# Transformer layer: rotary causal attention followed by a ternary-weight gated feed-forward

A Trainium2 kernel in raw Bass for eight cores, and a series of changes to it. Each change is traced through the code, then its result is given.

The host code gives each of eight batch items its own input map, and one program is recorded as five instruction queues, `pe`, `act`, `dve`, `pool` and `sp`. Each `Lane.do` returns a semaphore count as a token, later calls name the tokens they wait for, and `need` drops a wait that the lane has already made. The attention loop runs over `steps`: `scores` and the exponential run three steps ahead of `attend`, with five `E` slots, two `AV` banks and one `SU` bank for the row sums. The projections of later head pairs wait in `fill` and are popped between steps, while `later` and `tick` postpone recording of the rotary work, the normalisation and the stores by a number of ticks. The normalised heads go through DRAM to `aot` for the output projection, whose later tiles are projected inside the feed-forward loop over sixteen row tiles.

## The inputs

The reference program's inputs, by name, type and shape, before any split over the cores:

~~~text
L0_attn_x: float32 [8, 2048, 1024]
L0_attn_w_qkv: float32 [1024, 3072]
L0_attn_w_out: float32 [1024, 1024]
L0_ffn_w_gate: float32 [4096, 1024]
L0_ffn_w_up: float32 [4096, 1024]
L0_ffn_w_down: float32 [1024, 4096]
~~~

## The kernel

This version passes the check below. Parts that the changes do not touch are left out, as marked.

~~~python
import contextlib
import numpy as np
import ml_dtypes
import concourse.bass as bass
import concourse.mybir as mybir
from concourse.bass_utils import run_bass_kernel_spmd
F32 = mybir.dt.float32
F16 = mybir.dt.float16
BF16 = mybir.dt.bfloat16
FP8 = mybir.dt.float8e4
AF = mybir.ActivationFunctionType
ALU = mybir.AluOpType
AXX = mybir.AxisListType.X
S = 2048
D = 1024
H = 16
DH = 64
NP = 8
INNER = 4096
NT = 16
NW = INNER * D
CSTAB = 25.0
UN = 2048
INV2PI = float(np.float32(1.0 / (2.0 * np.pi)))
TPI_HI = float(np.float32(2.0 * np.pi))
TPI_LO = float(np.float32(2.0 * np.pi - np.float64(np.float32(2.0 * np.pi))))
PI_CL = float(np.nextafter(np.float32(np.pi), np.float32(0.0)))
# ... lines 28 to 30 left out
CONST_VALS = [0.0, -CSTAB, 1e-5, RND16, -RND16]
NCST = 16
SB0 = 16512
SBEND = 229368
class Lane:
    def __init__(self, sem, embed):
        self.sem = sem
        self.embed = embed
        self.n = 0
        self.q = []
        self.seen = {}
    def need(self, after):
        want = []
        for tok in after:
            if tok is None:
                continue
            sem, val = tok
            if self.seen.get(sem.name, 0) >= val:
                continue
            self.seen[sem.name] = val
            want = [w for w in want if w[0].name != sem.name] + [tok]
        return want
    def do(self, fn, *after):
        self.n += 1
        self.q.append((fn, self.need(after), self.sem, 1))
        return (self.sem, self.n)
    def quiet(self, fn, *after):
        self.q.append((fn, self.need(after), None, 0))
    def dma(self, slot, out, in_, *after):
        slot.n += 16
        self.q.append((lambda e: e.dma_start(out=out, in_=in_),
                       self.need(after), slot.sem, 16))
        return (slot.sem, slot.n)
    def turn(self, slot, out, in_, *after):
        slot.n += 16
        self.q.append((lambda e: e.dma_start_transpose(out=out, in_=in_),
                       self.need(after), slot.sem, 16))
        return (slot.sem, slot.n)
    def emit(self, eng):
        for fn, want, sem, k in self.q:
            last = None
            if self.embed and want:
                last = want[-1]
                want = want[:-1]
# ... lines 75 to 81 left out
class Slot:
    def __init__(self, sem):
        self.sem = sem
        self.n = 0
    def tok(self):
        return (self.sem, self.n)
def build_program():
    nc = bass.Bass("TRN2", target_bir_lowering=False)
    d_x = nc.dram_tensor("x", [S, D], F32, kind="ExternalInput").ap()
    d_xu = nc.dram_tensor("xu", [8, 128, UN], F32, kind="ExternalInput").ap()
    d_wqk = nc.dram_tensor("wqk", [8, 128, UN], F32, kind="ExternalInput").ap()
    d_wv = nc.dram_tensor("wv", [4, 128, UN], F32, kind="ExternalInput").ap()
    d_wo = nc.dram_tensor("wo", [4, 128, UN], F32, kind="ExternalInput").ap()
    d_wg = nc.dram_tensor("wg", [16, 128, UN], F32, kind="ExternalInput").ap()
    d_wu = nc.dram_tensor("wu", [16, 128, UN], F32, kind="ExternalInput").ap()
    d_wd = nc.dram_tensor("wd", [16, 128, UN], F32, kind="ExternalInput").ap()
    d_cst = nc.dram_tensor("cst", [128, NCST], F32, kind="ExternalInput").ap()
    d_pos = nc.dram_tensor("pos", [128, 512], F32, kind="ExternalInput").ap()
    d_ones = nc.dram_tensor("ones", [128, 128], F32, kind="ExternalInput").ap()
    d_out = nc.dram_tensor("out", [S, D], F32, kind="ExternalOutput").ap()
    d_tern = [nc.dram_tensor(f"tern{m}", [128, 16 * UN], FP8, kind="Internal").ap()
              for m in range(2)]
    d_aor = nc.dram_tensor("aor", [NP, 128, S], BF16, kind="Internal").ap()
    d_hq = nc.dram_tensor("hqs", [NT, 128, INNER], F16, kind="Internal").ap()
    d_y1 = nc.dram_tensor("y1s", [NT, 128, D], F32, kind="Internal").ap()
    d_tab = nc.dram_tensor("tab", [3, 32, S], BF16, kind="Internal").ap()
    es = contextlib.ExitStack()
    with es:
        def sem(name):
            return es.enter_context(nc.semaphore(name))
        pe = Lane(sem("pe"), False)
        act = Lane(sem("act"), True)
        dve = Lane(sem("dve"), True)
        pool = Lane(sem("pool"), True)
        sp = Lane(sem("sp"), False)
        def slots(name, n):
            return [Slot(sem(f"{name}{i}")) for i in range(n)]
        place = {"n": 0}
        def at(name, off, shape, dt):
            place["n"] += 1
            size = int(np.prod(shape[1:])) * mybir.dt.size(dt)
            assert SB0 + off + size <= SBEND, (off, shape)
            t = nc.alloc_sbuf_tensor_at(f"{name}_{place['n']}", [shape[0], int(np.prod(shape[1:]))],
                                        dt, offset=SB0 + off)
            v = t[:]
            if len(shape) == 3:
                v = v.rearrange("p (a b) -> p a b", a=shape[1])
            if len(shape) == 4:
                v = v.rearrange("p (a b c) -> p a b c", a=shape[1], b=shape[2])
            return v
        K = 1024
        cst = at("cst", 0, [128, NCST], F32)
        ones = at("ones", 320, [128, 128], F32)
        part = at("part", 832, [128, 3, 16], F32)
        wsc = at("wsc", 1024, [128, 16], F32)
        tiny = at("tiny", 1088, [128, 64], F32)
        dsc = at("dsc", 64, [128, NT], F32)
        st2 = at("st2", 128, [128, 40], F32)
        st = at("st", 1344, [128, 180], F32)
        onesb = at("onesb", 2080, [128, 64], BF16)
        O = 2208
        o_xT = O
        o_V = o_xT + 32 * K
        o_QK = o_V + 32 * K
        o_cs = o_QK + 24 * K
        o_E = o_cs + 8 * K
        o_LR = o_E + 10 * K
        o_ao = o_LR + 8 * K
        o_wqk = o_ao + 2 * K
        o_swp = o_wqk + 8 * K
        o_pb = o_swp + 8 * K
        o_ring = o_pb + 16 * K
        xT = at("xT", o_xT, [128, 8, S], BF16)
        V = at("V", o_V, [128, NT, H * DH], BF16)
        QK = [[at("QK", o_QK + (2 * b + w) * 4 * K, [128, S], BF16) for w in range(2)] for b in range(3)]
        cosT = at("cosT", o_cs, [128, S], BF16)
        sinT = at("sinT", o_cs + 4 * K, [128, S], BF16)
        E = [at("E", o_E + i * 2 * K, [128, 2, 512], BF16) for i in range(5)]
        Lb = [at("Lb", o_LR + i * 2 * K, [128, 512], F32) for i in range(2)]
        Rb = [at("Rb", o_LR + (2 + i) * 2 * K, [128, 512], F32) for i in range(2)]
        ao = [at("ao", o_ao + i * K, [128, 512], BF16) for i in range(2)]
        wqk = [at("wqk", o_wqk + i * 4 * K, [128, 8, 256], BF16) for i in range(2)]
        swp = [at("swp", o_swp + i * 4 * K, [128, S], BF16) for i in range(2)]
        wv = at("wv", o_pb, [128, 8, 1024], BF16)
        cmp_ = [at("cmp", o_pb + i * 4 * K, [128, UN], FP8) for i in range(2)]
        f8o = [at("f8o", o_pb + 8 * K + i * 2 * K, [128, UN], FP8) for i in range(4)]
        NR = 7
        ring = [at("ring", o_ring + i * 8 * K, [128, UN], F32) for i in range(NR)]
        tb = [at("tb", o_E + i * 2 * K, [128, 512], F32) for i in range(8)]
        tbb = [at("tbb", o_E + (16 + i) * K, [128, 512], BF16) for i in range(3)]
        TG = at("TG", o_xT, [128, 8, 4096], FP8)
        TD = at("TD", o_V, [128, 32, 1024], FP8)
        TU = at("TU", o_ring, [128, 8, 4096], FP8)
        wo = at("wo", o_wqk, [128, 8, 1024], BF16)
        h = at("h", o_QK, [128, 8, 512], F32)
        y2 = [at("y2", o_QK + 16 * K, [128, 1024], F32)]
        xqT = [at("xqT", o_cs + i * 2 * K, [128, 8, 128], BF16) for i in range(2)]
        sg = [at("sg", o_cs + 4 * K + i * K, [128, 512], BF16) for i in range(2)]
        hq = at("hq", o_E, [128, 8, 512], F16)
        hqT = at("hqT", o_LR, [128, 32, 128], BF16)
        y1 = [at("y1", o_pb + i * 4 * K, [128, 1024], F32) for i in range(2)]
        yr = [at("yr", o_pb + (2 + i) * 4 * K, [128, 1024], F32) for i in range(2)]
        o_tail = o_ring + 32 * K
        xt = [at("xt", o_tail + i * 8 * K, [128, 1024], F32) for i in range(2)]
        aot = [at("aot", o_tail + 4 * K + i * 8 * K, [128, 8, 128], BF16) for i in range(2)]
        xq = [at("xq", o_tail + 6 * K, [128, 1024], F16)]
        xraw = at("xraw", o_tail + 14 * K, [128, 8, 128], F16)
        hraw = at("hraw", o_tail + 16 * K, [128, 32, 128], F16)
        dstg = [at("dstg", o_tail + 16 * K, [128, UN], F32), at("dstg", o_LR, [128, UN], F32)]
        dcmp = [at("dcmp", o_QK + 16 * K + i * 2 * K, [128, UN], FP8) for i in range(2)]
        def banks(name, n=1):
            return es.enter_context(nc.psum_tensor(name, [128, n * 512], F32))[:]
        SC = [banks(f"sc_{i}", 2) for i in range(2)]
        AV = [banks(f"av_{i}") for i in range(2)]
        SU = banks("su")
        PJ = banks("pj")
        G = [SC[0][:, i * 512:(i + 1) * 512] for i in range(2)]
        U = [SC[1][:, i * 512:(i + 1) * 512] for i in range(2)]
        DN = AV
        OP = PJ
        def c_(i):
            return cst[:, i:i + 1]
        for i, v in enumerate(CONST_VALS):
            nc.const_aps.register(F32, v, c_(3 + i))
        s_c = slots("sc", 4)
        t_cst = sp.dma(s_c[0], cst, d_cst)
        t_pos = sp.dma(s_c[1], tb[0], d_pos)
        t_one = sp.dma(s_c[3], ones, d_ones)
        s_ring = slots("rg", NR)
        free = [None] * NR
        pend = []
        def load(src, i):
            t = sp.dma(s_ring[i], ring[i], src, free[i])
            pend.append((i, t))
        def take():
            return pend.pop(0)
# ... lines 218 to 221 left out
        NK = 4
# ... lines 223 to 242 left out
        def kept(u):
            return u[0] == "B" and u[2] >= 16 - NK
        def src_of(u):
            if u[0] == "qk":
                return d_wqk[u[1]]
            return wsrc[u[1]][u[2]]
# ... lines 249 to 251 left out
        def top_up(i):
            if nload["n"] < len(allsrc):
                load(allsrc[nload["n"]], i)
                nload["n"] += 1
# ... lines 256 to 271 left out
        for k, tk in ((1, b2), (0, b1), (2, a9)):
            for q in range(4):
                pool.dma(s_t[0], d_tab[k][:, q * 512:(q + 1) * 512],
                         tbb[k][q * 32:(q + 1) * 32, :], tk)
        tt = s_t[0].tok()
        for b in range(4):
            pool.dma(s_t[1], cosT[b * 32:(b + 1) * 32, :], d_tab[2], tt)
            pool.dma(s_t[1], sinT[b * 32:(b + 1) * 32, :], d_tab[0 if b % 2 else 1], tt)
        t_tab = s_t[1].tok()
        t_tabw = s_t[0].tok()
        t_onb = pool.do(lambda e: e.memset(onesb, 1.0))
        alt = {"n": 0}
        def cast(dst, i, tk, *after):
            srcap = ring[i]
            if len(dst.shape) == 3:
                srcap = srcap.rearrange("p (a b) -> p a b", a=dst.shape[1])
            alt["n"] += 1
            if alt["n"] > 7 or (alt["n"] > 2 and alt["n"] % 2 == 1):
                t = dve.do(lambda e: e.tensor_copy(dst, srcap), tk, *after)
            else:
                t = act.do(lambda e: e.activation(dst, srcap, AF.Copy), tk, *after)
            free[i] = t
            top_up(i)
            return t
# ... lines 296 to 313 left out
        pj_free = {"pj": None, "su": None}
        s_sw = slots("sw", 2)
        swp_free = [None] * 2
        qk_free = [None] * 3
        t_rope = {}
        fill = []
        def proj_group(c, w, nb, bk="pj"):
            B = PJ if bk == "pj" else SU
            out = []
            for kc in range(8):
                def one(kc=kc):
                    toks = []
                    if kc == 0:
                        while c not in t_wqk:
                            bg_item()
                        toks = [t_wqk[c], t_x[(nb, 0)], t_x[(nb, 1)], pj_free[bk]]
                    cuts = ((0, 128),) if c == 0 else ((0, 64), (64, 128))
                    for a, z in cuts:
                        fn = lambda e, a=a, z=z: e.matmul(
                            B[a:z, :], wqk[c % 2][:, kc, w * 128 + a:w * 128 + z],
                            xT[:, kc, nb * 512:(nb + 1) * 512], start=(kc == 0), stop=(kc == 7))
                        if kc == 7 and z == 128:
                            t = pe.do(fn)
                        else:
                            pe.quiet(fn, *toks)
                    if kc < 7:
                        return
                    dst = QK[c % 3][w][:, nb * 512:(nb + 1) * 512]
                    t2 = act.do(lambda e: e.activation(dst, B, AF.Copy), t, qk_free[c % 3])
                    pj_free[bk] = t2
                    if w == 0 and nb == 3:
                        wqk_free[c % 2] = t
                    if nb == 3:
                        rope(c, w, t2)
                out.append(one)
            return out
        def rope(c, w, t2):
            X, W = QK[c % 3][w], swp[w]
            def swap(bs):
                for b in bs:
                    o = b ^ 1
                    pool.dma(s_sw[w], W[b * 32:(b + 1) * 32, :], X[o * 32:(o + 1) * 32, :], t2, swp_free[w])
                if bs[0]:
                    later(11 if c else 5, lambda: finish(s_sw[w].tok()))
            def finish(ts):
                r1 = dve.do(lambda e: e.tensor_tensor(W, W, sinT, ALU.mult), ts, t_tab)
                r2 = dve.do(lambda e: e.tensor_tensor(X, X, cosT, ALU.mult))
                r3 = dve.do(lambda e: e.tensor_tensor(X, X, W, ALU.add), r1, r2)
                swp_free[w] = r3
                t_rope[(c, w)] = r3
            later(1 if c == 0 else 2, lambda: swap((0, 1)))
            later(1 if c == 0 else 3, lambda: swap((2, 3)))
        clock = {"n": 0}
        todo = []
        def later(n, fn):
            todo.append((clock["n"] + n, fn))
        def tick():
            clock["n"] += 1
            due = [f for d, f in todo if d <= clock["n"]]
            todo[:] = [(d, f) for d, f in todo if d > clock["n"]]
            for f in due:
                f()
        def flush():
            while todo:
                tick()
        def pair_proj(c):
            out = []
            for w in (1, 0):
                for nb in range(4):
                    out += proj_group(c, w, nb)
            return out
        t_part = [None] * 3
        thr_due = []
        def run_thr():
            while thr_due:
                m = thr_due.pop(0)
                if t_thr[m] is None:
                    thresholds(m)
# ... lines 392 to 400 left out
        def bg_item():
            u = seq.pop(0)
            i, tk = hold.pop((u[1], u[2])) if kept(u) else take()
            if u[0] == "qk":
# ... lines 405 to 407 left out
                free[i] = t_wqk[c]
                later(2, lambda: top_up(i))
                return
            kind, m, n = u
            if kind == "A":
                t = dve.do(lambda e: e.tensor_reduce(part[:, m, n:n + 1], ring[i], AXX, ALU.add,
                                                     apply_absolute_value=True), tk)
                t_part[m] = t
                if n >= 16 - NK and m < 2:
                    hold[(m, n)] = (i, t)
                else:
                    free[i] = t
                    later(2, lambda: top_up(i))
                if n == 15:
                    later(3, lambda: thr_due.append(m))
                return
            while t_thr[m] is None:
                if len(fill) % 8 == 0:
                    if m not in thr_due:
                        thr_due.append(m)
# ... lines 428 to 436 left out
            t2 = dve.do(lambda e: e.tensor_scalar(f8o[k4], cmp_[k], -F8_STEP, 1.0 / F8_STEP,
                                                  ALU.max, ALU.mult, saturate=False),
                        t1, f8tok[k4])
            cmp_free[k] = t2
            free[i] = t2
            slot = s_f8[k4]
            f8tok[k4] = (slot.sem, slot.n + 16)
            t_tern[m].append(f8tok[k4])
            def store():
                sp.dma(slot, d_tern[m][:, n * UN:(n + 1) * UN], f8o[k4], t2)
                top_up(i)
            later(2, store)
        def thresholds(m):
            a = dve.do(lambda e: e.tensor_reduce(tiny[:, m:m + 1], part[:, m, :], AXX, ALU.add), t_part[m])
            t = pe.do(lambda e: e.matmul(PJ[:, 0:1], ones, tiny[:, m:m + 1], start=True, stop=True),
                      a, t_one, pj_free["pj"])
            me = wsc[:, m * 4 + 2:m * 4 + 3]
            t1 = dve.do(lambda e: e.tensor_scalar(me, PJ[:, 0:1], 1.0 / NW, 1e-5, ALU.mult, ALU.max), t)
            pj_free["pj"] = t1
            t2 = dve.do(lambda e: e.reciprocal(tiny[:, 8 + m:9 + m], me), t1)
            t_thr[m] = dve.do(lambda e: e.tensor_scalar(wsc[:, m * 4:m * 4 + 1], tiny[:, 8 + m:9 + m], F8_STEP, None,
                                                        ALU.mult), t2)
        VB = [SC[i // 2][:, (i % 2) * 512:(i % 2 + 1) * 512] for i in range(4)]
        vb_free = [None] * 4
        vn = 0
        bgacc = 0.0
        t_V = {}
        for nb in range(4):
            for pb in ((0,), (1,), (2, 3), ())[nb]:
# ... lines 466 to 468 left out
            for hf in range(2):
                for tq in range(4 * nb, 4 * nb + 4):
                    b = vn % 4
                    vn += 1
                    for kc in range(8):
# ... lines 474 to 481 left out
                        else:
                            t = pe.do(fn)
                    dst = V[:, tq, hf * 512:(hf + 1) * 512]
                    sv = VB[b]
                    vb_free[b] = act.do(lambda e, dst=dst, sv=sv: e.activation(dst, sv, AF.Copy), t)
                    t_V[(tq, hf)] = vb_free[b]
                    if nb >= 1:
                        bgacc += (npre + 1) / 24.0
                        if bgacc >= 1:
                            bgacc -= 1
                            bg_item()
                    tick()
            t_wvdone["t"] = t
        SC = [t.rearrange("p (a b) -> p a b", a=2) for t in SC]
        LAG = 3
        NE = 5
        steps = [(c, j, kc) for c in range(NP) for j in range(4) for kc in range(4 * j + 3)]
        def parts_of(s):
            c, j, kc = steps[s]
            if kc == 4 * j + 2:
                return [(kc, 256, 0), (kc + 1, 384, 256)]
            lo = max(0, kc - 4 * j) * 128
            return [(kc, lo, lo)]
        nstep = len(steps)
        t_exp = {}
        t_av = {}
        t_E = {}
        av_free = [None, None]
        su_free = pj_free["su"]
        r_free = [None, None]
        s_ao = slots("ao", 2)
        ao_last = [None, None]
        ao_tok = {}
        nfill = 0.0
        for c in range(1, NP):
            fill += pair_proj(c)
        bgdone = 0.0
        bgrate = len(seq) / float(nstep - 52)
        blk = {"n": 0}
        t_lastsc = None
        def scores(s):
            c, j, kc = steps[s]
            Q, Kt = QK[c % 3]
            out = SC[s % 2]
            toks = [t_rope[(c, 0)], t_rope[(c, 1)], t_exp.get(s - 2)]
            if s < 2:
                toks += [vb_free[2 * s], vb_free[2 * s + 1]]
            ps = parts_of(s)
            for k, lo, at_ in ps:
                for hh in range(2):
                    p0 = hh * 64
                    fn = lambda e, p0=p0, hh=hh, k=k, lo=lo, at_=at_: e.matmul(
                        out[:, hh, at_:at_ + 512 - lo], Kt[p0:p0 + 64, k * 128:(k + 1) * 128],
                        Q[p0:p0 + 64, j * 512 + lo:(j + 1) * 512], start=True, stop=True)
                    if hh == 1 and k == ps[-1][0]:
                        t = pe.do(fn)
                    else:
                        pe.quiet(fn, *toks)
                        toks = []
            Et = E[s % NE]
            more = [t_av.get(s - NE)]
            if s < NE:
                more += [t_tabw]
            a, z = ps[0][2], ps[-1][2] + 512 - ps[-1][1]
            t2 = act.do(lambda e: e.activation(Et[:, :, a:z], out[:, :, a:z], AF.Exp,
                                               bias=c_(4), scale=0.125), t, *more)
            t_exp[s] = t2
            if len(ps) == 2:
                tri = Et.rearrange("p a (b q) -> p a b q", q=256)[:, :, :, 0:128]
                t2 = pool.do(lambda e: e.affine_select(tri, tri, [[0, 2], [0, 2], [1, 128]], ALU.is_ge, 0.0,
                                                       base=0, channel_multiplier=-1), t2)
            elif kc >= 4 * j:
                tri = Et[:, :, a:a + 128]
                t2 = pool.do(lambda e: e.affine_select(tri, tri, [[0, 2], [1, 128]], ALU.is_ge, 0.0,
                                                       base=0, channel_multiplier=-1), t2)
            t_E[s] = t2
            return t
        def attend(s):
            c, j, kc = steps[s]
            n = 4 * c + j
            sp_ = kc == 4 * j + 2
            todo_ = [(0, s)] if kc == 0 else [(0, s), (1, s - 1), (1, s)] if kc == 1 else [(0, s), (1, s)]
            for what, q in todo_:
                ps = parts_of(q)
                for k, lo, at_ in ps:
                    for hh in range(2):
                        dst = (AV[n % 2], SU)[what][hh * 64:(hh + 1) * 64, lo:512]
                        w = (V[:, k, (2 * c + hh) * 64:(2 * c + hh + 1) * 64], onesb)[what]
                        end = sp_ and q == s and k == ps[-1][0]
                        fn = lambda e, hh=hh, w=w, dst=dst, q=q, k=k, lo=lo, at_=at_, end=end: e.matmul(
                            dst, w, E[q % NE][:, hh, at_:at_ + 512 - lo], start=k == 0, stop=end)
                        toks = []
                        if what == 0 and hh == 0:
                            toks = [t_E[s], t_V[(k, c // 4)], t_onb]
                            if k == 0:
                                toks += [av_free[n % 2]]
                        if what == 1 and hh == 0 and k == 0:
                            toks = [su_free]
                        if what == 1 and hh == 1 and k == ps[-1][0]:
                            t_av[q] = pe.do(fn)
                        else:
                            pe.quiet(fn, *toks)
            if sp_:
                finish_block(c, j, n, t_av[s])
        def finish_block(c, j, n, t):
            nonlocal su_free
            p = n % 2
            more = [t_tabw] if n < 2 else []
            e1 = act.do(lambda e: e.activation(Lb[p], SU, AF.Ln), t, *more)
            su_free = e1
            e2 = act.do(lambda e: e.activation(Rb[p], Lb[p], AF.Exp, scale=-1.0), e1, r_free[p])
            def norm():
                o = ao[p]
                n2 = dve.do(lambda e: e.tensor_tensor(o, AV[p], Rb[p], ALU.mult), e2, ao_last[p], *more)
                r_free[p] = n2
                av_free[p] = n2
                def store():
                    ao_tok[(c, j)] = ao_last[p] = sp.dma(s_ao[p], d_aor[c][:, j * 512:(j + 1) * 512], o, n2)
                later(2, store)
            later(4 if c < NP - 1 else 2, norm)
        s_w = slots("w2", 8)
        t_w = [[None] * 4, [None] * 4]
        def load_w(m, dst, cells, q, *after):
            n = cells // 4
            t_w[m][q] = sp.dma(s_w[4 * m + q], dst[:, n * q:n * (q + 1), :],
                                 d_tern[m][:, q * 8192:(q + 1) * 8192].rearrange(
                                     "p (a b) -> p a b", a=n), *after, *t_tern[m])
        s_in = slots("in", 4)
        s_out = slots("ot", 2)
        aot_free = [None, None]
        xt_free = [None, None]
        t_in = {}
        def load_tile(t):
            p = t % 2
            a = sp.dma(s_in[p], aot[p], d_aor.rearrange("c p s -> p c s")[:, :, t * 128:(t + 1) * 128],
                      aot_free[p], *[ao_tok[(c, t // 4)] for c in range(NP)])
            b = sp.dma(s_in[2 + p], xt[p], d_x[t * 128:(t + 1) * 128, :], xt_free[p])
            t_in[t] = (a, b)
        op_free = None
        s_xr = Slot(sem("xr"))
        s_hr = slots("hr", 4)
        xraw_free = [None]
        hraw_free = [None] * 4
        t_xraw = {}
        t_hraw = {}
        g_free = [None, None]
        u_free = [None, None]
        dn_free = [None, None]
        sg_free = [None, None]
        h_free = [None] * 8
        hq_free = [None] * 8
# ... lines 633 to 642 left out
        LAGD = 4
        gmean, umean, dmean = wsc[:, 2:3], wsc[:, 6:7], wsc[:, 10:11]
        def col(t, i):
            k = (t % 5) * 36 + i
            return st[:, k:k + 1]
        def cols(t, i, n):
            k = (t % 5) * 36 + i
            return st[:, k:k + n]
# ... lines 651 to 659 left out
        def cols2(t, i, n):
            k = (t % 2) * 20 + i
            return st2[:, k:k + n]
# ... lines 663 to 665 left out
        def outproj(t, hf, cs=range(8)):
# ... lines 667 to 669 left out
            for c in cs:
                fn = lambda e, c=c: e.matmul(OP, aot[p][:, c, :], wo[:, c, hf * 512:(hf + 1) * 512],
                                             start=(c == 0), stop=(c == 7))
                if c == 0:
# ... lines 674 to 693 left out
            def rstd():
                if mode == "early":
                    a = act.do(lambda e: e.activation(col(t, 14), col(t, 13), AF.Ln, bias=c_(5)), tk1[t])
                    return act.do(lambda e: e.activation(col(t, 15), col(t, 14), AF.Exp, scale=-0.5), a)
                a = act.do(lambda e: e.activation(col(t, 14), col(t, 13), AF.Sqrt, bias=c_(5)), tk1[t])
                return dve.do(lambda e: e.reciprocal(col(t, 15), col(t, 14)), a)
            def scale(b):
                c = dve.do(lambda e: e.tensor_scalar(y, y, col(t, 12), col(t, 15), ALU.subtract, ALU.mult), b)
                t_y1s[t] = sp.dma(s_y1[t % 2], d_y1[t], y, c)
                d = dve.do(lambda e: e.tensor_reduce(col(t, 16), y, AXX, ALU.max, apply_absolute_value=True), c)
                f = dve.do(lambda e: e.tensor_scalar(col(t, 17), col(t, 16), 1e-5, 1.0 / 127.0,
                                                     ALU.max, ALU.mult), d)
                g = dve.do(lambda e: e.reciprocal(col(t, 18), col(t, 17)), f)
                dve.do(lambda e: e.tensor_tensor(col(t, 19), col(t, 17), gmean, ALU.mult))
                t_hs[t] = dve.do(lambda e: e.tensor_tensor(col(t, 20), col(t, 17), umean, ALU.mult))
                return g
            def quant(g):
                t_xq[t] = act.do(lambda e: e.activation(xq[0], y, AF.Identity, bias=c_(6), scale=col(t, 18)),
                                 g, xq_free)
                y1_free[t % 2] = [t_y1s[t], t_xq[t]]
                xturn(t)
# ... lines 715 to 725 left out
        def xturn(t):
            nonlocal xq_free
            xq_free = t_xraw[t] = sp.turn(s_xr, xraw, xq[0], t_xq[t], xraw_free[0])
        def xtrans(t):
            o = xqT[t % 2].rearrange("p a b -> p (a b)")
            t_xqT[t] = dve.do(lambda e: e.tensor_scalar(o, xraw.rearrange("p a b -> p (a b)"), -RND16, None, ALU.add),
                              t_xraw[t], xqT_free[t % 2])
            xraw_free[0] = t_xqT[t]
# ... lines 734 to 780 left out
        def hturn(t, g):
            t_hraw[g] = sp.turn(s_hr[g], hraw[:, g * 8:(g + 1) * 8, :], d_hq[t][:, g * 1024:(g + 1) * 1024],
                                t_hs_[(t, g)], hraw_free[g])
        def yload(t):
            t_yr[t] = sp.dma(s_yr[t % 2], yr[t % 2], d_y1[t], t_y1s[t], yr_free[t % 2])
        def htrans(t, g):
            o = hqT[:, g * 8:(g + 1) * 8, :].rearrange("p a b -> p (a b)")
            r = hraw[:, g * 8:(g + 1) * 8, :].rearrange("p a b -> p (a b)")
            t_hqT[g] = dve.do(lambda e: e.tensor_scalar(o, r, -RND16, None, ALU.add), t_hraw[g], t_dn.get(g))
            hraw_free[g] = t_hqT[g]
            if t + 1 < NT:
                hturn(t + 1, g)
# ... lines 793 to 817 left out
        def evac(t, banks_, tm):
            y = yr[t % 2]
            o = y2[0]
            for hf in range(2):
                sl = slice(hf * 512, (hf + 1) * 512)
                a = dve.do(lambda e, sl=sl, hf=hf: e.scalar_tensor_tensor(
                    o[:, sl], banks_[hf], dsc[:, t:t + 1], y[:, sl], ALU.mult, ALU.add),
                    tm[hf], t_yr[t], s_out[0].tok())
                bank_free[id(banks_[hf])] = a
                b = dve.do(lambda e, sl=sl, hf=hf: e.bn_stats(cols2(t, 6 * hf, 6), o[:, sl]), a)
            yr_free[t % 2] = a
            t_stat[t] = dve.do(lambda e: e.bn_aggr(cols2(t, 12, 2), cols2(t, 0, 12)), b)
        def norm2(t):
            o = y2[0]
            a = act.do(lambda e: e.activation(cols2(t, 14, 1), cols2(t, 13, 1), AF.Sqrt, bias=c_(5)), t_stat[t])
            b = dve.do(lambda e: e.reciprocal(cols2(t, 15, 1), cols2(t, 14, 1)), a)
            for hf in range(2):
                sl = slice(hf * 512, (hf + 1) * 512)
                c = dve.do(lambda e, sl=sl: e.tensor_scalar(o[:, sl], o[:, sl], cols2(t, 12, 1), cols2(t, 15, 1),
                                                            ALU.subtract, ALU.mult), b)
                sp.dma(s_out[0], d_out[t * 128:(t + 1) * 128, sl], o[:, sl], c)
# ... lines 839 to 844 left out
        def dload(i):
            t_ds[i] = sp.dma(s_ds[i % 2], dstg[i % 2], d_wd[i], ds_free[i % 2])
        def dunit(i, step):
# ... lines 848 to 855 left out
            else:
                o = TD[:, 2 * i:2 * i + 2, :].rearrange("p a b -> p (a b)")
                t_td[i] = dcmp_free[k] = dve.do(lambda e: e.tensor_scalar(o, dcmp[k], -F8_STEP, 1.0 / F8_STEP,
                                                                          ALU.max, ALU.mult, saturate=False),
                                                t_op[i], end1[0])
        stage = {"tg": 0, "tu": 0, "wo": 0, "in": 0}
        wo_in = []
        def tu(q):
            load_w(1, TU, 8, q, free[q])
        def put_wo(q):
            i, tk = wo_in[q]
            t_wo.append(dve.do(lambda e: e.tensor_copy(wo[:, 2 * q:2 * q + 2, :],
                                                       ring[i].rearrange("p (a b) -> p a b", a=2)),
                               tk, *wqk_free, *swp_free))
            free[i] = t_wo[-1]
            if i < 4:
                tu(i)
        def last_pair(s):
            nonlocal op_free, xq_free
            if not stage["tg"] and not fill:
                stage["tg"] = 1
                for q in range(4):
                    later(1 + 4 * q, lambda q=q: load_w(0, TG, 8, q, wqk_free[(NP - 1) % 2]))
            if not stage["tu"] and not seq and t_thr[2] is not None:
                stage["tu"] = 1
                wo_in.extend(take() for q in range(4))
                held = [i for i, tk in wo_in]
                for n, q in enumerate(q for q in range(4) if q not in held):
                    later(2 + 3 * n, lambda q=q: tu(q))
            if stage["tu"] and not stage["wo"] and all((NP - 1, w) in t_rope for w in range(2)):
                stage["wo"] = 1
                for q in range(4):
                    later(1 + q, lambda q=q: put_wo(q))
            if stage["wo"] and not stage["in"] and len(t_wo) == 4 and (NP - 1, 0) in ao_tok:
                stage["in"] = 1
                xt_free[:] = [free[4], free[5]]
                aot_free[:] = [free[4], free[5]]
                xq_free = free[4]
                xraw_free[0] = free[5]
# ... lines 895 to 901 left out
                for t in range(2):
                    for hf in range(2):
                        for a in range(2):
                            later(n, lambda t=t, hf=hf, a=a: outproj(t, hf, range(4 * a, 4 * a + 4)))
                            n += 1
                    if t == 0:
                        later(n, lambda: norm1(0, "early"))
                later(n + 5, lambda: xtrans(0))
                later(n + 5, lambda: norm1(1, "early"))
        skip = -1
        for s in range(nstep + LAG):
            if s < nstep:
                c, j, kc = steps[s]
                if j == 0 and kc == 0:
                    while not all((c, w) in t_rope for w in range(2)):
                        if fill and len(fill) > 64 * (NP - 1 - c):
                            fill.pop(0)()
                        tick()
                    if c > 0:
                        qk_free[(c - 1) % 3] = t_lastsc
                t_lastsc = scores(s)
                nfill += 2.7 if c == 0 else 1.78
                while fill and nfill >= 1:
                    if s == skip:
                        break
                    nfill -= 1
                    fill.pop(0)()
                    if len(fill) % 8 == 0:
                        skip = s + 1
                        break
                if len(fill) % 8 == 0:
                    run_thr()
            if s >= LAG:
                attend(s - LAG)
            tick()
            if c >= NP - 2:
                last_pair(s)
            bgdone += bgrate
            while seq and bgdone >= 1:
                bgdone -= 1
                bg_item()
        end1 = [(pe.sem, pe.n), (act.sem, act.n)]
        flush()
        assert 0 in t_xqT and 1 in t_xq
        ds_free[1] = r_free[1]
        g_free[:] = [t_exp[nstep - 2]] * 2
# ... lines 948 to 951 left out
        for t in range(NT + LAGD):
            td = t - LAGD
            if t < NT:
# ... lines 955 to 960 left out
                for n in range(8):
                    if 0 < t <= LAGD and n in (1, 2, 3):
                        hquant(t - 1, [n])
                    gateup(t, n)
                    if parts and n < 2:
                        parts.pop(0)()
                    if t < LAGD:
                        dunit(4 * t + n // 2, n % 2)
                    if n == 1 and t + 2 < NT:
                        outproj(t + 2, 1)
                    if td >= 0 and n % 2 == 0:
                        htrans(td, n // 2)
                    if n == 3 and td >= 1:
                        norm2(td - 1)
                    if n == 5 and t + 1 < NT:
                        xtrans(t + 1)
                    if n == 7 and t + 2 < NT:
                        norm1(t + 2, "apart" if t < LAGD else "whole")
                if t == LAGD - 1:
# ... lines 980 to 989 left out
            else:
                B = DN if (t - NT) % 2 else G
# ... lines 992 to 1004 left out
        def _(e):
            sp.emit(e)
            for sl in s_out:
                if sl.n:
                    e.wait_ge(sl.sem, sl.n)
        @block.tensor
        def _(e):
            pe.emit(e)
        @block.scalar
        def _(e):
            act.emit(e)
        @block.vector
        def _(e):
            dve.emit(e)
        @block.gpsimd
        def _(e):
            pool.emit(e)
    return nc
def _units(w, cols):
    kk, nn = w.shape
    per = UN // cols
    a = w.reshape(kk // 128 // per, per, 128, nn // cols, cols)
    a = a.transpose(3, 0, 2, 1, 4).reshape(-1, 128, UN)
    return np.ascontiguousarray(a)
def kernel(L0_attn_x, L0_attn_w_qkv, L0_attn_w_out, L0_ffn_w_gate, L0_ffn_w_up,
           L0_ffn_w_down):
    x = np.ascontiguousarray(np.asarray(L0_attn_x, dtype=np.float32))
    wqkv = np.asarray(L0_attn_w_qkv, dtype=np.float32)
    wout = np.asarray(L0_attn_w_out, dtype=np.float32)
    wgT = np.asarray(L0_ffn_w_gate, dtype=np.float32).T
    wuT = np.asarray(L0_ffn_w_up, dtype=np.float32).T
    wdT = np.asarray(L0_ffn_w_down, dtype=np.float32).T
    q = wqkv[:, 0:1024].reshape(8, 128, 8, 128)
    k = wqkv[:, 1024:2048].reshape(8, 128, 8, 128)
    qk = np.stack([q, k], axis=3)
    wqk_u = np.ascontiguousarray(qk.transpose(2, 1, 0, 3, 4).reshape(8, 128, UN))
    wv_u = _units(wqkv[:, 2048:3072], 512)
    wo_u = _units(wout, 1024)
    wg_u = _units(wgT, 512)
    wu_u = _units(wuT, 512)
    wd_u = _units(wdT, 1024)
    if64 = 1.0 / (10000.0 ** (np.arange(0, DH, 2, dtype=np.float64) / DH))
    fr = np.tile(if64, 4)
    hi = fr.astype(np.float32)
    lo = (fr - hi.astype(np.float64)).astype(np.float32)
    cst = np.zeros((128, NCST), dtype=np.float32)
    cst[:, 0] = hi
    cst[:, 1] = lo
    for i, v in enumerate(CONST_VALS):
        cst[:, 3 + i] = v
    pos = np.repeat(np.arange(S, dtype=np.float32).reshape(4, 512), 32, axis=0)
    ones = np.ones((128, 128), dtype=np.float32)
    nc = build_program()
    in_maps = []
    for b in range(8):
        in_maps.append({
            "x": np.ascontiguousarray(x[b]), "xu": _units(x[b].T, 512),
            "wqk": wqk_u, "wv": wv_u, "wo": wo_u, "wg": wg_u, "wu": wu_u, "wd": wd_u,
            "cst": cst, "pos": np.ascontiguousarray(pos), "ones": ones,
        })
# ... lines 1065 to 1067 left out
~~~

## The check

Each version is built for the chip and then run in the instruction-level simulator with its race detector on. The run must end, and the outputs must be finite and agree with the reference within bounds. A version can fail by a data race (a PSUM bank conflict among them), a semaphore race, a deadlock, NaN or inf, wrong values, a read of memory that it has not written, or a refusal by the build. The simulator fills memory that was never written with NaN and refuses most reads of bytes that still belong to an earlier tile.

## Change 1, to the kernel above

~~~diff
--- before.py
+++ after.py
@@ -339,7 +339,10 @@
                     if kc < 7:
                         return
                     dst = QK[c % 3][w][:, nb * 512:(nb + 1) * 512]
-                    t2 = act.do(lambda e: e.activation(dst, B, AF.Copy), t, qk_free[c % 3])
+                    if c == 0:
+                        t2 = act.do(lambda e: e.activation(dst, B, AF.Copy), t, qk_free[c % 3])
+                    else:
+                        t2 = dve.do(lambda e: e.tensor_copy(dst, B), t, qk_free[c % 3])
                     pj_free[bk] = t2
                     if w == 0 and nb == 3:
                         wqk_free[c % 2] = t
@@ -354,7 +357,7 @@
                     o = b ^ 1
                     pool.dma(s_sw[w], W[b * 32:(b + 1) * 32, :], X[o * 32:(o + 1) * 32, :], t2, swp_free[w])
                 if bs[0]:
-                    later(11 if c else 5, lambda: finish(s_sw[w].tok()))
+                    later(15 if c else 5, lambda: finish(s_sw[w].tok()))
             def finish(ts):
                 r1 = dve.do(lambda e: e.tensor_tensor(W, W, sinT, ALU.mult), ts, t_tab)
                 r2 = dve.do(lambda e: e.tensor_tensor(X, X, cosT, ALU.mult))
~~~

For pairs after the first, the change moves the copy of `PJ` into `QK` from `act` to `dve`, and it delays `finish` from 11 to 15 ticks. Two things are to be checked: whether `finish` reads `X` and `W` only after the `dve` copies and the `s_sw` transfers have landed, and whether `finish` records `swp_free[w]` before the next pair's `swap` on the same `w` reads it.

For `c > 0`, `proj_group` records one `dve` copy per `nb`, and the last one's token `t2` goes to `rope`. Every `dve.do` adds one to the same semaphore, so `t2` needs all four copies complete. The two `swap` calls queue four transfers behind `t2`, each adding 16 to `s_sw[w]`, and `finish` takes the token after both. The Trainium skill, "VectorE: DVE Perf Modes", states that queue order alone does not make a Vector read after a write safe. Here `r1` waits on `ts`, which already implies the copies, and `r2` stands behind that wait; `r3` waits on `r1` and `r2`.

The second `swap` is recorded 3 ticks after `rope`, and `finish` 15 after that, 18 in all. The same `w` returns after 64 `fill` items. At 2.7 per step, with one step skipped after each group of 8, a group takes three steps, so 64 items take 24 steps; at 1.78 they take longer. Each step ticks at least once, so the next `swap` comes 26 or more ticks after the old `rope`, when `swp_free[w] = r3` is already set.

Verdict: it passes the check.

Result: the version passed the check.

## Change 2, on top of change 1

~~~diff
--- before.py
+++ after.py
@@ -601,7 +601,7 @@
                 def store():
                     ao_tok[(c, j)] = ao_last[p] = sp.dma(s_ao[p], d_aor[c][:, j * 512:(j + 1) * 512], o, n2)
                 later(2, store)
-            later(4 if c < NP - 1 else 2, norm)
+            later(6 if c < NP - 1 else 2, norm)
         s_w = slots("w2", 8)
         t_w = [[None] * 4, [None] * 4]
         def load_w(m, dst, cells, q, *after):
@@ -923,7 +923,7 @@
                     if c > 0:
                         qk_free[(c - 1) % 3] = t_lastsc
                 t_lastsc = scores(s)
-                nfill += 2.7 if c == 0 else 1.78
+                nfill += 3.0 if c == 0 else 1.78
                 while fill and nfill >= 1:
                     if s == skip:
                         break
~~~

The change delays `norm` from 4 to 6 ticks for all pairs but the last, and it raises the first pair's `nfill` step to 3.0. Two things are to be checked: whether each `QK` buffer's `qk_free` is recorded before the projection that refills it, and whether `norm` records `av_free[p]` before `attend` opens the next block on the same `AV` bank.

`qk_free[0]` is first set at step 36, where pair 1 starts, before that step pops any item. Pair 3 is the first to refill `QK[0]`, and its first copy is `fill` item 136. The first pair's 36 steps supply 36 × 3.0 = 108 items, so the token is recorded in time.

`finish_block` for block 3 (`c = 0`, `j = 3`, `p = 1`) runs in some step e. With a delay of 6, `norm` runs in the tick that ends step e+5. Block 4 has `j = 0` and takes three steps, so `attend` opens block 5 on `AV[1]` in step e+4 and adds its second key block in e+5, both before that tick. At e+4 `av_free[1]` still holds block 1's token.

The `pe` writes of block 5 therefore do not wait for block 3's `norm`. That `tensor_tensor` waits on `e2`, which follows block 3's matmuls and none of block 5's. `dve` reads `AV[1]` with `pe` writing the same bank and quadrants, which the Trainium skill, "PSUM — Partial Sum Buffer", lists as a collision.

Verdict: it fails with a data race.

Result: the version failed with a data race.

~~~text
PsumBankConflict: PSUM bank conflict (core 0): DVE READ(av_1) and the earlier PE WRITE(av_1) both use PSUM bank 5, partitions 0-31, and nothing orders them: the earlier instruction is PE instruction #838 and engine DVE is only synchronized with PE instructions through #833. Two engines may not access one 2048-byte PSUM bank within the same 32-partition quadrant at the same time, reads included and whether or not their bytes overlap (here partitions 0-63 on PE and 0-127 on DVE): the bank is one single-ported RAM per partition and the hardware does not arbitrate. On trn2 the NEFF runs to completion and NRT reports TRAINIUM_NC_ERROR_TYPE_PSUM_COLLISION (NRT_EXEC_COMPLETED_WITH_ERR, code 1004), a colliding read can return corrupted data and a colliding Activation or DVE write is mostly dropped; measured for every pairing of a PE write, an Activation read or write and a DVE read or write in one block, clean across quadrants and across banks. Order the two with a semaphore wait, or put them on different banks. (neuron-cc's scheduler fences such pairs, in a pass concourse does not run; Tile serializes the accesses to each PSUM bank.)
[cut]
~~~

## Change 3, to the kernel above

~~~diff
--- before.py
+++ after.py
@@ -138,7 +138,7 @@
         dsc = at("dsc", 64, [128, NT], F32)
         st2 = at("st2", 128, [128, 40], F32)
         st = at("st", 1344, [128, 180], F32)
-        onesb = at("onesb", 2080, [128, 64], BF16)
+        onesb = at("onesb", 2080, [128, 32], BF16)
         O = 2208
         o_xT = O
         o_V = o_xT + 32 * K
@@ -156,9 +156,10 @@
         QK = [[at("QK", o_QK + (2 * b + w) * 4 * K, [128, S], BF16) for w in range(2)] for b in range(3)]
         cosT = at("cosT", o_cs, [128, S], BF16)
         sinT = at("sinT", o_cs + 4 * K, [128, S], BF16)
-        E = [at("E", o_E + i * 2 * K, [128, 2, 512], BF16) for i in range(5)]
-        Lb = [at("Lb", o_LR + i * 2 * K, [128, 512], F32) for i in range(2)]
-        Rb = [at("Rb", o_LR + (2 + i) * 2 * K, [128, 512], F32) for i in range(2)]
+        EZ = at("E", o_E, [128, 6, 1024], BF16)
+        E = [EZ[:, i, :].rearrange("p (a b) -> p a b", a=2) for i in range(5)]
+        Lb = [at("Lb", o_E + (12 + i) * K, [128, 256], F32) for i in range(2)]
+        Rb = [at("Rb", o_E + (14 + i) * K, [128, 256], F32) for i in range(2)]
         ao = [at("ao", o_ao + i * K, [128, 512], BF16) for i in range(2)]
         wqk = [at("wqk", o_wqk + i * 4 * K, [128, 8, 256], BF16) for i in range(2)]
         swp = [at("swp", o_swp + i * 4 * K, [128, S], BF16) for i in range(2)]
@@ -503,6 +504,7 @@
             lo = max(0, kc - 4 * j) * 128
             return [(kc, lo, lo)]
         nstep = len(steps)
+        t_zero = pool.do(lambda e: e.memset(EZ[:, 5, :], 0.0), t_tabw, t_tab)
         t_exp = {}
         t_av = {}
         t_E = {}
@@ -564,20 +566,41 @@
             for what, q in todo_:
                 ps = parts_of(q)
                 for k, lo, at_ in ps:
-                    for hh in range(2):
-                        dst = (AV[n % 2], SU)[what][hh * 64:(hh + 1) * 64, lo:512]
-                        w = (V[:, k, (2 * c + hh) * 64:(2 * c + hh + 1) * 64], onesb)[what]
-                        end = sp_ and q == s and k == ps[-1][0]
-                        fn = lambda e, hh=hh, w=w, dst=dst, q=q, k=k, lo=lo, at_=at_, end=end: e.matmul(
-                            dst, w, E[q % NE][:, hh, at_:at_ + 512 - lo], start=k == 0, stop=end)
+                    strips = []
+                    for d in (range(2) if what == 0 else (0,)):
+                        for par in range(2):
+                            bs = [b for b in (par, par + 2) if b * 128 >= lo]
+                            strips += [(d, par, hh, bs) for hh in range(2) if bs]
+                    for i, (d, par, hh, bs) in enumerate(strips):
+                        r = 32 * (2 * par + hh)
+                        O = AV[n % 2][r:r + 32, d * 256:(d + 1) * 256] if what == 0 else SU[r:r + 32, 0:256]
+                        src_ = E[q % NE][:, hh, :]
+                        if len(bs) == 2:
+                            O = O.rearrange("p (b i) -> p b i", b=2)
+                            src_ = src_.rearrange("p (b o i) -> p b o i", b=2, o=2)[:, :, par, :]
+                            assert at_ == lo
+                        else:
+                            O = O[:, 128 * (bs[0] // 2):128 * (bs[0] // 2) + 128]
+                            a = bs[0] * 128 - lo + at_
+                            src_ = src_[:, a:a + 128]
+                        if k == 0 and what == 0 and d == 0:
+                            z = q % NE
+                            O = AV[n % 2][r:r + 32, :].rearrange("p (d b i) -> p d b i", d=2, b=2)
+                            src_ = EZ[:, z:6:5 - z, hh * 512:(hh + 1) * 512].rearrange(
+                                "p d (b o i) -> p d b o i", b=2, o=2)[:, :, :, par, :]
+                        v = (2 * c + hh) * 64 + d * 32
+                        w = (V[:, k, v:v + 32], onesb)[what]
+                        end = k == 4 * j + 2 + par and (d == 1 or what == 1)
+                        fn = lambda e, w=w, O=O, src_=src_, k=k, d=d, end=end: e.matmul(
+                            O, w, src_, start=k == 0 and d == 0, stop=end)
                         toks = []
-                        if what == 0 and hh == 0:
+                        if what == 0 and i == 0:
                             toks = [t_E[s], t_V[(k, c // 4)], t_onb]
                             if k == 0:
                                 toks += [av_free[n % 2]]
-                        if what == 1 and hh == 0 and k == 0:
+                        if what == 1 and i == 0 and k == 0:
                             toks = [su_free]
-                        if what == 1 and hh == 1 and k == ps[-1][0]:
+                        if what == 1 and i == len(strips) - 1 and k == ps[-1][0]:
                             t_av[q] = pe.do(fn)
                         else:
                             pe.quiet(fn, *toks)
@@ -587,12 +610,15 @@
             nonlocal su_free
             p = n % 2
             more = [t_tabw] if n < 2 else []
-            e1 = act.do(lambda e: e.activation(Lb[p], SU, AF.Ln), t, *more)
+            e1 = act.do(lambda e: e.activation(Lb[p], SU[:, 0:256], AF.Ln), t, *more)
             su_free = e1
             e2 = act.do(lambda e: e.activation(Rb[p], Lb[p], AF.Exp, scale=-1.0), e1, r_free[p])
             def norm():
                 o = ao[p]
-                n2 = dve.do(lambda e: e.tensor_tensor(o, AV[p], Rb[p], ALU.mult), e2, ao_last[p], *more)
+                two = lambda ap: ap.rearrange("p (d q) -> p d q", d=2)
+                n2 = dve.do(lambda e: e.tensor_tensor(two(o), two(AV[p]),
+                                                      Rb[p].unsqueeze(1).broadcast_to([128, 2, 256]),
+                                                      ALU.mult), e2, ao_last[p], *more)
                 r_free[p] = n2
                 av_free[p] = n2
                 def store():
@@ -613,8 +639,11 @@
         t_in = {}
         def load_tile(t):
             p = t % 2
-            a = sp.dma(s_in[p], aot[p], d_aor.rearrange("c p s -> p c s")[:, :, t * 128:(t + 1) * 128],
-                      aot_free[p], *[ao_tok[(c, t // 4)] for c in range(NP)])
+            r, q0 = 64 * (t % 2), t // 4 * 512 + t % 4 // 2 * 128
+            for d in range(2):
+                a = sp.dma(s_in[p], aot[p][64 * d:64 * d + 64], d_aor.rearrange("c p s -> p c s")[
+                    r:r + 64, :, q0 + 256 * d:q0 + 256 * d + 128],
+                           aot_free[p], *[ao_tok[(c, t // 4)] for c in range(NP)])
             b = sp.dma(s_in[2 + p], xt[p], d_x[t * 128:(t + 1) * 128, :], xt_free[p])
             t_in[t] = (a, b)
         op_free = None
@@ -1039,7 +1068,7 @@
     qk = np.stack([q, k], axis=3)
     wqk_u = np.ascontiguousarray(qk.transpose(2, 1, 0, 3, 4).reshape(8, 128, UN))
     wv_u = _units(wqkv[:, 2048:3072], 512)
-    wo_u = _units(wout, 1024)
+    wo_u = _units(wout.reshape(8, 2, 2, 32, 1024).transpose(0, 2, 1, 3, 4).reshape(1024, 1024), 1024)
     wg_u = _units(wgT, 512)
     wu_u = _units(wuT, 512)
     wd_u = _units(wdT, 1024)
~~~

The change splits `attend` into 32-partition strips with packed sums in `SU`, adds a zero slice to `EZ`, and rearranges `Lb`, `Rb`, `load_tile` and `wo_u` to match. Two things are to be checked: whether the zeros in `EZ[:, 5, :]` are written before the first matmul reads them, and whether the strip layout in `AV` agrees with `norm`, `load_tile` and `wo_u`.

`t_zero` comes from a `pool` memset recorded before the step loop, and `attend` does not list it. The first reader of slice 5 is `attend(0)`, whose first matmul waits on `t_E[0]`. At step 0 `kc >= 4 * j` holds, so `t_E[0]` belongs to a later `pool` `affine_select`. Every `pool.do` adds one to the same semaphore, so that count includes the memset. `Lb` and `Rb` start 12 KiB into the region, past the slice at 10 to 12 KiB.

Strip `r = 32 * (2 * par + hh)` holds head `2c + hh` and query blocks `par` and `par + 2`; column half `d` holds dimension half `d`. The Trainium skill, "PSUM — Partial Sum Buffer", states that a first matmul clears written-bits over the whole bank in its quadrants. The only start per quadrant, at `d == 0`, writes both halves, the second with zeros, and the `d == 1` matmuls add to it.

`norm` applies the same 256 sums to both halves. `load_tile` takes row half `t % 2` and one column range per `d`, giving partitions in order `d`, `hh`, dimension, as `transpose(0, 2, 1, 3, 4)` orders `wo_u`.

Verdict: it passes the check.

Result: the version passed the check.

## Change 4, to the kernel above

~~~diff
--- before.py
+++ after.py
@@ -354,7 +354,7 @@
                     o = b ^ 1
                     pool.dma(s_sw[w], W[b * 32:(b + 1) * 32, :], X[o * 32:(o + 1) * 32, :], t2, swp_free[w])
                 if bs[0]:
-                    later(11 if c else 5, lambda: finish(s_sw[w].tok()))
+                    later(15 if c else 5, lambda: finish(s_sw[w].tok()))
             def finish(ts):
                 r1 = dve.do(lambda e: e.tensor_tensor(W, W, sinT, ALU.mult), ts, t_tab)
                 r2 = dve.do(lambda e: e.tensor_tensor(X, X, cosT, ALU.mult))
@@ -920,7 +920,7 @@
                     if c > 0:
                         qk_free[(c - 1) % 3] = t_lastsc
                 t_lastsc = scores(s)
-                nfill += 2.7 if c == 0 else 1.78
+                nfill += 3.0 if c == 0 else 1.78
                 while fill and nfill >= 1:
                     if s == skip:
                         break
~~~

The change delays `finish` from 11 to 15 ticks for pairs after the first and raises the first pair's `nfill` step from 2.7 to 3.0. Two things are to be checked: whether `finish` records `swp_free[w]` before the next pair's `swap` on the same `w` reads it, and whether `qk_free` is recorded before the projection that refills each `QK` buffer.

`rope` records the second `swap` 3 ticks after the last copy, and `finish` follows 15 ticks later, 18 in all. The same `w` comes round after 64 `fill` items, in eight groups of 8, with a step skipped after each group. At 3.0 per step the groups end at steps 2, 5, 7, 10 and so on, in a cycle of three, two and three steps. For `w = 1`, pair 1 ends at step 10 and pair 2 at step 31. Its first `swap` follows 2 ticks later, 23 ticks after pair 1's `rope`, so `swp_free[1]` is recorded 5 ticks before it is read. At 1.78 the spacing is wider.

`qk_free[(c - 1) % 3]` is set at pair `c`'s first step, before that step pops items, and pair `c + 2` refills that buffer. For `c = 1`, at most 36 × 3.0 = 108 items are popped by then, and pair 3's first copy is item 136. Each later pair supplies 36 × 1.78 = 64.08 items against 64 per projection, so the gap of 28 items shrinks by only 0.08 per pair. Both tokens exist when they are read.

Verdict: it passes the check.

Result: the version passed the check.

## Change 5, to the kernel above

~~~diff
--- before.py
+++ after.py
@@ -1039,7 +1039,7 @@
     qk = np.stack([q, k], axis=3)
     wqk_u = np.ascontiguousarray(qk.transpose(2, 1, 0, 3, 4).reshape(8, 128, UN))
     wv_u = _units(wqkv[:, 2048:3072], 512)
-    wo_u = _units(wout, 1024)
+    wo_u = _units(wout.reshape(8, 2, 2, 32, 1024).transpose(0, 2, 1, 3, 4).reshape(1024, 1024), 1024)
     wg_u = _units(wgT, 512)
     wu_u = _units(wuT, 512)
     wd_u = _units(wdT, 1024)
~~~

The change reorders the rows of `wout` on the host before `_units` packs them into `wo_u`, exchanging the two middle axes within each group of 128 rows. Two things are to be checked: whether the new row order within each group matches the partition order of `aot` in `outproj`, and whether each row stays in the group that `outproj` pairs with `aot[p][:, c, :]`.

`attend` writes `AV[n % 2][hh * 64:(hh + 1) * 64, ...]` from the 64 columns of `V` that belong to head `2 * c + hh`. `norm` keeps that partition order, `store` copies it to `d_aor[c]`, and `load_tile` copies all 128 rows to `aot[p]`. Partition `hh * 64 + d * 32 + i` of `aot` therefore holds head `hh` of the pair, dimension `d * 32 + i`. The new expression views each 128-row group as `hh`, `d`, `i` and emits it as `d`, `hh`, `i`. Rows 0 to 31 and 96 to 127 keep their places, while rows 32 to 63 and 64 to 95 change places.

`transpose(0, 2, 1, 3, 4)` leaves the first axis of 8 alone, so each row stays in its group `c`, and `_units` with `put_wo` still place that group in `wo[:, c, :]`. The pairing by `c` holds.

Within the group, `outproj` contracts equal partitions of `aot[p][:, c, :]` and `wo[:, c, ...]`. Partitions 32 to 63 multiply the first head's upper dimensions by the second head's lower rows, and partitions 64 to 95 the reverse. The projection sums wrong products for half of its inputs, so `out` is wrong.

Verdict: it gives wrong values.

Result: the version gave wrong values.

~~~text
output 0 (8, 2048, 1024): relative error 9.116e-02 (under 2e-2 is asked for); farthest at (3, 1, 794): -3.3030850887298584 for -0.4465075433254242
~~~

## Change 6, on top of change 1

~~~diff
--- before.py
+++ after.py
@@ -357,7 +357,7 @@
                     o = b ^ 1
                     pool.dma(s_sw[w], W[b * 32:(b + 1) * 32, :], X[o * 32:(o + 1) * 32, :], t2, swp_free[w])
                 if bs[0]:
-                    later(15 if c else 5, lambda: finish(s_sw[w].tok()))
+                    later(11 if c else 5, lambda: finish(s_sw[w].tok()))
             def finish(ts):
                 r1 = dve.do(lambda e: e.tensor_tensor(W, W, sinT, ALU.mult), ts, t_tab)
                 r2 = dve.do(lambda e: e.tensor_tensor(X, X, cosT, ALU.mult))
@@ -923,7 +923,7 @@
                     if c > 0:
                         qk_free[(c - 1) % 3] = t_lastsc
                 t_lastsc = scores(s)
-                nfill += 2.7 if c == 0 else 1.78
+                nfill += 3.0 if c == 0 else 1.78
                 while fill and nfill >= 1:
                     if s == skip:
                         break
~~~

The change returns the `finish` delay to 11 ticks for pairs after the first and raises the first pair's `nfill` step from 2.7 to 3.0. Two things are to be checked: whether `qk_free` is recorded before the `dve` copy that refills each `QK` buffer, and whether both `swap` calls are recorded before `finish` takes `s_sw[w].tok()`.

The `dve` copy waits on `t` and on `qk_free[c % 3]`, read when its last `fill` item is popped. The slot of pair `c - 1` is recorded at the first step of pair `c`, ahead of that step's pops. Pair 3 is the first to reuse a buffer, with its first copy at item 136; the 36 steps of the first pair supply 108 items at 3.0. After that each pair's 36 steps supply 64.08 items, while each projection takes 64, so the last reuse, by pair 7, still finds its token recorded: at most 364 items are popped against item 392.

`rope` schedules `swap((0, 1))` at 2 ticks and `swap((2, 3))` at 3. Only the second has a nonzero `bs[0]`, and it schedules `finish` 11 ticks later, at 14. The lambda calls `s_sw[w].tok()` when it runs, so the count holds all four transfers, 64 increments for this pair. The next `swap` on the same `w` needs eight more groups, 21 steps or more at 3.0, plus 2 ticks. It neither enters that count nor runs before `swp_free[w]` is set. `r1` waits on the transfers, and they wait on the copies through `t2`.

Verdict: it passes the check.

Result: the version passed the check.

## Change 7, to the kernel above

~~~diff
--- before.py
+++ after.py
@@ -613,8 +613,11 @@
         t_in = {}
         def load_tile(t):
             p = t % 2
-            a = sp.dma(s_in[p], aot[p], d_aor.rearrange("c p s -> p c s")[:, :, t * 128:(t + 1) * 128],
-                      aot_free[p], *[ao_tok[(c, t // 4)] for c in range(NP)])
+            r, q0 = 64 * (t % 2), t // 4 * 512 + t % 4 // 2 * 128
+            for d in range(2):
+                a = sp.dma(s_in[p], aot[p][64 * d:64 * d + 64], d_aor.rearrange("c p s -> p c s")[
+                    r:r + 64, :, q0 + 256 * d:q0 + 256 * d + 128],
+                           aot_free[p], *[ao_tok[(c, t // 4)] for c in range(NP)])
             b = sp.dma(s_in[2 + p], xt[p], d_x[t * 128:(t + 1) * 128, :], xt_free[p])
             t_in[t] = (a, b)
         op_free = None
~~~

The change makes `load_tile` fill `aot[p]` with two 64-partition transfers, taken from a row half and two column ranges of `d_aor`, in place of one 128-partition transfer. Two things are to be checked: whether the token kept in `t_in[t]` covers both transfers on `s_in[p]`, and whether the selected rows and columns of `d_aor` are those that `store` in `finish_block` wrote for tile `t`.

Each `sp.dma` on `s_in[p]` adds 16 to `slot.n`, and `a` keeps the token of the second call. Its value counts both transfers in full, so a wait on it means that both halves of `aot[p]` have landed. The columns read stay inside the 512 of block `t // 4`, and the listed `ao_tok` entries cover that whole block for every `c`. The ordering therefore holds.

`attend` puts head `2 * c + hh` at partitions `hh * 64` onward and query `j * 512 + q` at column `q`. `store` writes that to `d_aor[c][:, j * 512:(j + 1) * 512]` unchanged. Tile `t` thus needs all 128 rows at columns `t * 128` to `t * 128 + 127`.

For `t = 0`, `r` and `q0` are 0. The first transfer brings rows 0 to 63 at columns 0 to 127, which is right. The second brings the same rows at columns 256 to 383 into partitions 64 to 127, where the second head's columns 0 to 127 belong. For `t = 1` both transfers take rows 64 to 127, at columns 0 and 256, and neither range is 128 to 255. `outproj` contracts misplaced heads and queries against `wo`, so `out` is wrong.

Verdict: it gives wrong values.

Result: the version gave wrong values.

~~~text
output 0 (8, 2048, 1024): relative error 1.025e-01 (under 2e-2 is asked for); farthest at (1, 128, 798): 1.9246727228164673 for -0.6324180960655212
~~~
